# A change to a kernel

A Trainium2 kernel in Tile. Each change is traced through the code before it is run; then its result is given, and at the end why.

## The inputs

From the reference program:

~~~python
kernel_name = 'mk_gnn_preln_d1_gnn_r8_719f78'
~~~

The reference program's inputs, by name, type and shape:

~~~text
x: float32 [12500, 128]
src: int32 [212500]
dst: int32 [212500]
edge_attr_128: float32 [212500, 128]
edge_weight1: float32 [212500, 1]
L0_gnn_Wq: float32 [128, 128]
L0_gnn_bq: float32 [128]
L0_gnn_Wk: float32 [128, 128]
L0_gnn_bk: float32 [128]
L0_gnn_Wv: float32 [128, 128]
L0_gnn_bv: float32 [128]
L0_gnn_Wo: float32 [128, 128]
L0_gnn_bo: float32 [128]
L0_gnn_lam: float32 []
~~~

## The kernel

This version passes the check below. Parts that the changes do not touch are left out, as marked.

~~~python
from contextlib import ExitStack
import numpy as np
import concourse.bass as bass
import concourse.tile as tile
from concourse import mybir
from concourse._compat import with_exitstack
F32 = mybir.dt.float32
BF = mybir.dt.bfloat16
FR = mybir.dt.float32r
I32 = mybir.dt.int32
AF = mybir.ActivationFunctionType
ALU = mybir.AluOpType
AX = mybir.AxisListType
PSUM = bass.MemoryType.PSUM
DRAM = bass.MemoryType.DRAM
P = 128
# ... lines 17 to 21 left out
FAR = 1e30
NS = 4
W = 512
STEP = 3132
OFF = 49
GIVEN = (("ident", P), ("col", 8), ("win", 13), ("gather", 96), ("marked", P), ("spread", NS * P))
NGIVEN = sum(n for _, n in GIVEN)
NFIRST = sum(n for _, n in GIVEN[:3])
def base(c):
    return (482 * c) >> 4
def fixed_tables(edges):
    chunks = -(-edges // (NS * W))
    rows = chunks * W // P
# ... lines 35 to 38 left out
    first = STEP * s + base((r - s * rows) // (W // P)) - OFF
    pre = STEP - base(chunks - 1)
    one = np.ones((P, 1))
# ... lines 42 to 47 left out
    parts = [p == c, np.concatenate(col, 1), first - 1, gather.reshape(P, -1),
# ... lines 49 to 51 left out
def tile_sorted_path(ctx: ExitStack, tc: tile.TileContext, flag, tables, x, src, dst, edge_attr, edge_weight,
                     Wq, bq, Wk, bk, Wv, bv, Wo, bo, lam, out):
    nc = tc.nc
    N, F = x.shape
    E = src.shape[0]
    NJ = W // P
    NC = -(-E // (NS * W))
    Q = NC * W
    RS = Q // P
    NR = NS * RS
# ... lines 62 to 70 stand in the diff
    NB = -(-N // P)
    NREST = N - (NB - 1) * P
    NQB = -(-NLOC // P)
    NROWS = STEP * (NS - 1) + NQB * P
    EDGE = 32
    OVER = NLOC - STEP
    LEAD = STEP - base(NC - 1)
    FEND = STEP - LEAD
    NFIN = -(-(FEND - OFF) // P)
    FIN0 = FEND - NFIN * P
    TAIL = N - (STEP * (NS - 1) - OFF + FEND)
    assert OVER == 2 * OFF and 0 <= FIN0 <= OFF and LEAD + OVER == P and 0 < TAIL <= P
    NSTAT = NS * NFIN + NS
    SN = STEP * (NS - 1) + FEND + P
# ... lines 85 to 91 stand in the diff
    qp_tab = dram.tile([NQB * P, NS, 2 * F], F32, name="qp_tab")
    dl_tab = dram.tile([1 + NR, P], BF, name="dl_tab")
    far_tab = dram.tile([1 + NR, P], F32, name="far_tab")
    att_tab = dram.tile([1 + NR, P], F32, name="att_tab")
    wT = consts.tile([P, 4, F], F32, name="wT")
    bk_c = consts.tile([P, 1], F32, name="bk_c")
    bv_c = consts.tile([P, 1], F32, name="bv_c")
    bq_c = consts.tile([P, 1], F32, name="bq_c")
# ... lines 100 to 106 stand in the diff
    given = consts.tile([P, NGIVEN], F32, name="given")
    view, o = {}, 0
    for name, n in GIVEN:
        view[name] = given[:, o:o + n]
        o += n
    assert o == NGIVEN
    ident, win = view["ident"], view["win"]
    row, row_pre, row_neg, row_pre_neg, eps, ones, off_c = (view["col"][:, i:i + 1] for i in range(7))
    gather = view["gather"].rearrange("p (i c) -> p i c", i=3)
# ... lines 116 to 121 stand in the diff
            r0 = s * STEP + k * P
            nc.sync.dma_start(q[:, s, :], q_tab[r0:r0 + P, :])
        return [
            lambda: nc.vector.tensor_add(q, q, bq_r[:, None, :].to_broadcast([P, NS, F])),
            lambda: nc.scalar.copy(parts[:, :, 0, :], q),
# ... lines 127 to 129 left out
    def q_parts():
        return work.tile([P, NS, 2, F], FR, name="qw")
    class Step:
# ... lines 133 to 176 left out
        def raw_stats(self, s):
            qs = self.qs[s] if self.c >= 0 else self.pre
            if s == 0:
                ns = self.raw_n = NS if self.c >= 0 else 1
                self.raw_mean = work.tile([P, NS * NJ, 2], F32, name="raw_mean")
                self.raw_inv = work.tile([P, NS * NJ, 1], F32, name="raw_inv")
            raw = work.tile([P, NJ, 6], F32, name="raw")
            for j in range(NJ):
                nc.vector.bn_stats(raw[:, j, :], qs[:, j, :])
            for j in range(NJ):
                nc.vector.bn_aggr(self.raw_mean[:, s * NJ + j, :], raw[:, j, :])
        def raw_root(self):
            n = self.raw_n * NJ
            nc.scalar.activation(self.raw_inv[:, :n], self.raw_mean[:, :n, 1:2], AF.Sqrt, bias=eps)
        def raw_norm(self, s):
            qs = self.qs[s] if self.c >= 0 else self.pre
            if s == 0:
                n = self.raw_n * NJ
                nc.vector.reciprocal(self.raw_inv[:, :n], self.raw_inv[:, :n])
            for j in range(NJ):
                i = s * NJ + j
                nc.vector.tensor_scalar(qs[:, j, :], qs[:, j, :], self.raw_mean[:, i, 0:1],
                                        self.raw_inv[:, i, :], op0=ALU.subtract, op1=ALU.mult)
        def load_window(self):
            self.qw = q_parts()
            nc.sync.dma_start(self.qw.bitcast(F32).rearrange("p s i f -> p (s i f)"),
                              qp_tab[self.b0:self.b0 + P].rearrange("r s f -> r (s f)"))
        def load_edges(self):
            self.make_sources()
            self.load_features(*range(NS))
# ... lines 207 to 224 stand in the diff
                    assert here < P
                    nc.sync.dma_start(ea[:here, 0, :], edge_attr[e0:E, :])
                    nc.sync.dma_start(ea[here:, 0, :], edge_attr[:P - here, :])
                else:
                    nc.sync.dma_start(ea[:, :n, :],
                                      edge_attr[e0:e0 + w, :].rearrange("(j p) f -> p j f", p=P))
        def load_tables(self):
            c = self.c
            w = W if c >= 0 else P
            self.dl = work.tile([P, NS, W], BF, name="dl")
            self.far_all = work.tile([P, W], F32, name="far")
            self.att_all = work.tile([P, W], F32, name="att")
            def rows(t):
                if c < 0:
                    return t[:NR].rearrange("(s r) p -> s r p", s=NS)[:, 0, :]
                return t[1:].rearrange("(s r) p -> s (r p)", s=NS)[:, c * W:c * W + w]
            nc.sync.dma_start(self.dl[:, :, :w], rows(dl_tab)[None].to_broadcast([P, NS, w]))
            for to, t in ((self.far_all, far_tab), (self.att_all, att_tab)):
                nc.sync.dma_start(to[:, :w], rows(t)[:, None, :].to_broadcast([NS, 32, w]))
        def one_hot(self, h):
            if self.chunk is None:
                w = W if self.c >= 0 else P
                self.hot[h] = work.tile([P, 2, W], FR, name="hot")
                hot, dl = self.hot[h][:, :, :w], self.dl[:, 2 * h:2 * h + 2, :w]
                if h not in ON_ACT:
                    nc.vector.tensor_scalar(hot, dl, row if self.c >= 0 else row_pre, None,
                                            op0=ALU.is_equal)
                else:
                    nc.scalar.activation(dl, dl, AF.Abs, bias=row_neg if self.c >= 0 else row_pre_neg)
                    nc.scalar.activation(hot, dl, AF.Relu, bias=ones, scale=-1.0)
        def turn(self, u, t):
            t_ps = ps.tile([P, NJ, P], F32, name="tp")
            for i, (s, j) in enumerate(self.units[u]):
                nc.tensor.transpose(t_ps[:, i, :], t[s][:, self.j0 + j, :], ident)
            return t_ps
        def turn_ea(self, u):
            n = len(self.units[u])
            t_ps = self.turn(u, self.ea)
            self.eT[u] = work.tile([P, NJ, P], F32, name="eT")
            nc.scalar.copy(self.eT[u][:, :n], t_ps[:, :n])
        def turn_qs(self, u):
# ... lines 266 to 275 stand in the diff
            n = len(self.units[u])
            k_ps = ps1.tile([P, NJ, P], F32, name="k_ps")
            nc.tensor.matmul(k_ps[:, :n], wT[:, 1, :], self.eT[u][:, :n], start=True, stop=True)
            self.k[u] = work.tile([P, NJ, P], F32, name="k")
            nc.scalar.activation(self.k[u][:, :n], k_ps[:, :n], AF.Identity, bias=bk_c)
        def far_q(self, u):
            self.d_ps[u] = ps.tile([P, NJ, P], F32, name="qd")
            n, o = self.n, self.j0 * P
            for a, (s, j) in enumerate(self.units[u]):
                if j:
                    continue
                for i in range(2):
                    nc.tensor.matmul(self.d_ps[u][:, a:a + n], self.qw[:, s, i, :],
                                     self.hot[s // 2][:, s % 2, o:o + self.w],
                                     start=(i == 0), stop=(i == 1))
        def products(self, u):
            n = len(self.units[u])
            prod = prods.tile([P, 3, NJ, P], F32, name="prod")
            k, qs, qd = (t[u][:, :n] for t in (self.k, self.qsT, self.d_ps))
            nc.vector.tensor_mul(prod[:, 0, :n], k, qs)
            nc.vector.tensor_mul(prod[:, 1, :n], k, qd)
            nc.vector.tensor_mul(prod[:, 2, :n], qs, qd)
            for a, (s, j) in enumerate(self.units[u]):
                if j == 0:
                    self.prod[s] = prod[:, :, a:a + self.n]
        def logits(self):
            w = self.w
            self.l_ps = ps1.tile([P, W], F32, name="l_ps")
            for i in range(3):
# ... lines 305 to 335 stand in the diff
                if before is not None:
                    first = (before.den if t is self.den else before.num)[:n, before.w - 1:before.w]
                nc.vector.tensor_tensor_scan(t[:n, :w], keep, add, first, op0=ALU.mult, op1=ALU.add)
        def turn_sums(self, t):
            n = self.rows
            b_ps = ps1.tile([P, NJ, P], F32, name="misc")
            for j in range(self.n):
                nc.tensor.transpose(b_ps[:, j, :n], t[:n, j * P:(j + 1) * P], ident[:n, :n])
            tT = late.tile([P, NJ, P], F32, name="tT")
            nc.scalar.copy(tT[:, :self.n, :n], b_ps[:, :self.n, :n])
            self.turned.append(tT)
        def marks(self):
            ns, n = self.ns, self.n
            self.pick = late.tile([P, NS, NJ, P], F32, name="pick", bufs=1)
            at_end = last[:, self.c, :ns, self.j0:self.j0 + n]
            nc.vector.tensor_tensor(self.pick[:, :ns, :n, :],
                                    marked[:, None, None, :].to_broadcast([P, ns, n, P]),
                                    at_end[:, :, :, None].to_broadcast([P, ns, n, P]), op=ALU.is_equal)
        def ends(self):
            self.n_ps = n_ps = ps1.tile([P, NS, P], F32, name="misc")
            for i, tT in enumerate(self.turned):
# ... lines 357 to 359 left out
                                         tT[:, j, 32 * s:32 * s + 32], self.pick[:, s, j, :],
                                         start=(j == 0), stop=(j == self.n - 1))
        def keep_ends(self):
            here = table[:self.rows, :, EDGE + self.b0:EDGE + self.b0 + P]
# ... lines 364 to 390 stand in the diff
            if g < NT2:
                xg[g] = node.tile([P, G, F], F32, name="xg", bufs=4)
                b0, b1 = g * G, min((g + 1) * G, NB - 1)
                if b1 == NB - 1:
                    nc.gpsimd.memset(xg[g][:, NB - 1 - b0, :], 0.0)
                nc.sync.dma_start(xg[g][:, :b1 - b0, :],
                                  x[b0 * P:b1 * P, :].rearrange("(b p) f -> p b f", p=P))
# ... lines 398 to 403 stand in the diff
        w_in = small.tile([P, 3, F], F32, name="f_w_in")
        fill = small.tile([4, P], F32, name="fill")
        nc.gpsimd.memset(fill, 1.0)
        att_flat = att_tab.rearrange("r p -> (r p)")
        past = att_flat[P + E:].rearrange("(a b) -> a b", a=4)
        nc.sync.dma_start(past, fill[:, :past.shape[1]])
        nc.sync.dma_start(att_flat[None, :P], fill[:1, :])
        weight = edge_weight.rearrange("e o -> (e o)")
        other = small.tile([1, 1], I32, name="other")
        nc.vector.tensor_scalar(other, lam_sb, 1.0, None, op0=ALU.not_equal)
        power = nc.values_load(other[0:1, 0:1])
        with tc.If(power > 0) as is_one:
# ... lines 416 to 422 stand in the diff
            nc.gpsimd.tensor_tensor(wt, wt, lam_all.to_broadcast([P, JE + 1]), op=ALU.pow)
            nc.sync.dma_start(att_flat[P:P + JE * P].rearrange("(p j) -> p j", p=P), wt[:, :JE])
            nc.sync.dma_start(att_flat[P + JE * P:P + E].rearrange("(p j) -> p j", j=1),
                              wt[:E - JE * P, JE:])
        with is_one.Else():
            nc.sync.dma_start(att_flat[P:P + E].rearrange("(a b) -> a b", a=500),
                              weight.rearrange("(a b) -> a b", a=500))
        node_ps = head.enter_context(tc.tile_pool(name="f_node_ps", bufs=2, space=PSUM))
        prep_ps = head.enter_context(tc.tile_pool(name="f_prep_ps", bufs=2, space=PSUM))
        def turn_weight(i, w_in):
            w_ps = prep_ps.tile([P, 4, P], F32, name="f_t_ps")
            nc.tensor.transpose(w_ps[:, 0, :], w_in, ident)
            nc.scalar.copy(wT[:, i, :], w_ps[:, 0, :])
        def turned(t, planes):
            t_ps = prep_ps.tile([P, 4, P], F32, name="f_t_ps")
            for i, g in enumerate(planes):
# ... lines 439 to 493 stand in the diff
                m_ps = turned(mark, range(g0, g0 + ng))
                r = g0 * P
                while r < (g0 + ng) * P:
                    s = r // RS
                    r2 = min((s + 1) * RS, (g0 + ng) * P)
                    nc.scalar.copy(
                        last[:, (r - s * RS) // NJ:(r2 - s * RS) // NJ, s, :],
                        m_ps[:, r - g0 * P:r2 - g0 * P].rearrange("p (c j) -> p c j", j=NJ))
                    r = r2
            def check_order():
# ... lines 504 to 512 stand in the diff
                nc.vector.scalar_tensor_tensor(bad, outer, 1.0, bad, op0=ALU.is_lt, op1=ALU.add)
                most = small.tile([P, 1], F32, name="most")
                nc.vector.tensor_reduce(most, bad.rearrange("q g i -> q (g i)"), AX.X, ALU.max)
                nc.vector.tensor_add(worst, worst, most)
                long = small.tile([NS - 1, 1], F32, name="long")
                nc.vector.tensor_tensor(long, cut[:, 0:1], cut[:, 1:2], op=ALU.is_equal)
                nc.vector.tensor_add(worst[:NS - 1, :], worst[:NS - 1, :], long)
                sum_ps = prep_ps.tile([P, 4, P], F32, name="f_t_ps")
                nc.tensor.matmul(sum_ps[:1, 0, :1], worst, ones, start=True, stop=True)
                nc.vector.tensor_copy(flag, sum_ps[:1, 0, :1])
            loc = gap = mark = None
            cut = small.tile([NS - 1, 2], I32, name="f_cut")
            parts0 = q_parts()
            def load_more():
                nc.sync.dma_start(given[:, NFIRST:], tables[:, NFIRST:])
                for j, w in enumerate((Wk, Wv, Wo)):
# ... lines 529 to 540 left out
            def load_cut():
                for i in range(2):
                    ends = dst[i * P:i * P + (NS - 1) * Q].rearrange("(s e) -> s e", e=Q)
# ... lines 544 to 556 left out
            def keep_stats():
                t_ps = prep_ps.tile([P, 4, P], F32, name="f_t_ps")
                for i in range(2):
                    nc.tensor.transpose(t_ps[:NB, i, :], stats_all[:, i, :], ident)
                flat = small.tile([P, 2, P], F32, name="flat")
                nc.scalar.copy(flat[:NB], t_ps[:NB, :2, :])
                nc.sync.dma_start(st_tab[:, OFF:OFF + NB * P].rearrange("i (b p) -> b i p", p=P),
                                  flat[:NB])
# ... lines 565 to 571 stand in the diff
                at_time(SPOT_AT + j, lambda j=j: spots(4 * j))
            at_time(5, load_cut)
            at_time(6, places)
            at_time(8, steps_up)
            for i in range(GATHER_AT, NH + 3):
                at_time(i, lambda: gathers(PER))
            at_time(NH + 3, lambda: gathers(len(nodes_todo)))
            at_time(6, lambda: start[0].load_features(*range(NS)))
            for s in range(NS):
                at_time(11 + 2 * s, lambda s=s: start[1].load_features(s))
                if s < NS - 1 and RAW > 1:
                    at_time(19 + 2 * s, lambda s=s: start[2].load_features(s))
            at_time(10, mark_ends, lambda: nc.scalar.copy(marked, view["marked"]))
            for j in range(3):
                at_time(9 + j, lambda j=j: turn_weight(j + 1, w_in[:, j, :]))
# ... lines 587 to 592 stand in the diff
            def split_first():
                nonlocal split0
                split0 = split_q(0, parts0)
            at_time(23, split_first)
            for j in range(4):
                at_time(25 + (j + 1) // 2, lambda j=j: split0[j]())
            pre, one, *_ = start
            at_time(RAW_AT, lambda: pre.raw_stats(0))
            at_time(RAW_AT + 1, pre.raw_root, lambda: pre.raw_norm(0))
            for s in range(NS):
                at_time(RAW_AT + 1 + s, lambda s=s: one.raw_stats(s))
            at_time(RAW_AT + 5, one.raw_root)
            for s in range(2):
                at_time(RAW_AT + 6 + s, lambda s=s: one.raw_norm(s))
            at_time(NH + 4, keep_stats)
            stats_all = small.tile([P, 2, NB], F32, name="stats_all")
            mean, hs, hT, h_ps, q_ps, qg = {}, {}, {}, {}, {}, {}
            for i in range(NH + 5):
# ... lines 611 to 615 left out
                if 2 <= i <= NH + 1:
                    k = i - 2
                    hs[k] = node.tile([P, H, F], F32, name="f_h", bufs=3)
                    for b in range(min(H, NB - k * H)):
# ... lines 620 to 625 left out
                        else:
                            eng = nc.gpsimd if who == "P" else nc.vector
                            eng.tensor_scalar(h, xb, mean[n // G][:, n % G, 0:1],
                                              stats_all[:, 0, n:n + 1], op0=ALU.subtract, op1=ALU.mult)
                if 3 <= i <= NH + 2:
# ... lines 631 to 635 left out
                    hT[k] = node.tile([P, H, P], F32, name="f_hT")
# ... lines 637 to 669 left out
    late = ctx.enter_context(tc.tile_pool(name="f_late", bufs=2))
    ps = ctx.enter_context(tc.tile_pool(name="f_ps", bufs=2, space=PSUM))
    ps1 = ctx.enter_context(tc.tile_pool(name="f_ps1", bufs=1, space=PSUM))
# ... lines 673 to 678 left out
    def load_stats():
# ... lines 680 to 687 left out
        def turn():
            t_ps = ps1.tile([P, 2, P], F32, name="fin")
# ... lines 690 to 693 left out
    def nodes_out(parts, queues=(nc.sync,)):
# ... lines 695 to 708 left out
        def turn(hn):
# ... lines 710 to 712 left out
            hT = work.tile([P, NS, P], F32, name="hT", bufs=1)
# ... lines 714 to 719 left out
        def weigh():
            s_ps = ps1.tile([P, NS, P], F32, name="fin")
            for b, (_, _, _, rs, _) in enumerate(parts):
                for i, (s, r) in enumerate(rs):
# ... lines 724 to 726 left out
        def project():
            o_ps = ps1.tile([P, NS, F], F32, name="fin")
            for b in range(nb):
                nc.tensor.matmul(o_ps[:, b, :], v[:, b, :], wT[:, 3, :], start=True, stop=True)
            return lambda: finish(o_ps)
        def finish(o_ps):
            y = work.tile([P, NS, F], F32, name="hn", bufs=1)
            nc.vector.tensor_add(y, o_ps, bo_r[:, None, :].to_broadcast([P, nb, F]))
            nc.vector.scalar_tensor_tensor(y, y, SLOPE, y, op0=ALU.mult, op1=ALU.max)
            nc.vector.tensor_add(y, y, xb)
# ... lines 737 to 743 stand in the diff
        for n in cuts.get(c, (NJ,)):
            jobs.append((c, j, n))
            j += n
    NT = len(jobs)
# ... lines 748 to 762 stand in the diff
            if callable(more):
                later.insert(0, more)
    def open_step(t):
        nonlocal next_q
        while next_q < NQB and base(min(max(jobs[t][0], 0) + 4, NC - 1)) + P > next_q * P:
            later.extend(split_q(next_q, work.tile([P, NS, 2, F], FR, name="parts", bufs=1)))
            next_q += 1
# ... lines 770 to 778 stand in the diff
        steps[t] = Step(c, j0, n, steps[jobs.index((c, 0, cuts[c][0]))] if j0 else None)
        steps[t].load()
    def finish_nodes(done):
        nonlocal next_fin
        while next_fin < NFIN and FIN0 + (next_fin + 1) * P <= done:
            c0 = FIN0 + next_fin * P
            r = late.tile([P, P], F32, name="ratio", bufs=1)
            blocks = []
            for s in range(NS):
                n0 = s * STEP - OFF + c0
                lo = max(-n0, 0)
                skip = lo if s == 0 or next_fin else OVER - c0
                blocks.append((n0, (lo, P), (skip, P), [(s, r[:, :])], s * NFIN + next_fin))
# ... lines 792 to 799 stand in the diff
        if step.c >= 0 and step.n_ps is not None:
            step.keep_ends()
            step.n_ps = None
            kept = next(t for t in steps if steps[t] is step) + 1
            finish_nodes(base(jobs[kept][0]) if kept < NT else NLOC)
    with tc.manual_schedule(engines={mybir.EngineType.PE, mybir.EngineType.DVE,
                                     mybir.EngineType.Activation,
                                     mybir.EngineType.Pool}):
        before = late.tile([P, P], F32, name="before", bufs=1)
        after = late.tile([P, P], F32, name="after", bufs=1)
        nc.gpsimd.memset(before, 0.0)
        open_step(0)
        later.extend(load_stats())
        steps[0].one_hot(0)
        steps[0].one_hot(1)
        steps[0].turn_ea(0)
        steps[0].turn_qs(0)
        pending = None
        rest = []
        for t in range(NT + 2):
            now, old, older, oldest = (steps.get(t - i) for i in range(4))
            if t + 1 < NT:
                open_step(t + 1)
            coming = steps.get(t + 1)
            short = t > RAW and (now is None or now.n < NJ)
            for s in range(NS):
                if s == 0 and oldest is not None:
                    keep(oldest)
# ... lines 828 to 833 stand in the diff
                    nxt.turn_qs(s2)
                if here:
                    now.far_q(s)
                if pending is not None:
                    pending[0].products(pending[1])
                pending = (now, s) if here else None
                if s == 2 and coming is not None and coming.n == NJ:
                    coming.one_hot(0)
                if s == 3 and coming is not None and coming.n < NJ:
                    coming.one_hot(0)
                    coming.one_hot(1)
                if s == 0 and now is not None and now.n == NJ:
# ... lines 846 to 853 stand in the diff
                              keep=lambda: keep(older))
                for name in (SHORT if short else LONG)[s].split():
                    if name in do:
                        do[name]()
                for f in early.get((t, s), ()):
                    f()
                run_later()
            if t == NT - 5:
                ratio(after, -LEAD, P)
                blocks = [(s * STEP - OFF - LEAD, (0, P), (0, P), [(s - 1, before), (s, after)],
                           NS * NFIN + s - 1)
                          for s in range(1, NS)]
                blocks.append(((NS - 1) * STEP - OFF + FEND, (0, TAIL), (0, TAIL), [(NS - 1, before)],
# ... lines 867 to 879 left out
def tile_general_path(ctx: ExitStack, tc: tile.TileContext, x, src, dst, edge_attr,
                              edge_weight, Wq, bq, Wk, bk, Wv, bv, Wo, bo, lam, out):
    nc = tc.nc
    N, F = x.shape
    E = src.shape[0]
    NH = -(-N // P)
    NREST = N - (NH - 1) * P
    NPART, NFIN = 14, 7
    assert F == P and NH % NPART == 0 and NH % NFIN == 0
    J = E // P
    EREST = E - J * P
    B = 4
    assert J % B == 0 and 0 < EREST < P
    C = 16
    SB = P * C
    NS = -(-E // (4 * SB))
    Q = NS * SB
    R = 32
    LOG, ATT, DST = 24, 24, 25
    consts = ctx.enter_context(tc.tile_pool(name="consts", bufs=1))
    dram = ctx.enter_context(tc.tile_pool(name="dram", bufs=1, space=DRAM))
# ... lines 901 to 905 left out
    ident = consts.tile([P, P], F32, name="ident")
    nc.vector.tensor_scalar(ident, jp, 0.0, None, op0=ALU.is_equal)
# ... lines 908 to 910 left out
    nc.vector.tensor_scalar(ident_hi, ident, float(P), None, op0=ALU.mult)
# ... lines 912 to 915 left out
    slots = consts.tile([P, P], BF, name="slots")
    nc.gpsimd.iota(slots, pattern=[[1, P]], base=0, channel_multiplier=0,
                   allow_small_or_imprecise_dtypes=True)
# ... lines 919 to 930 left out
    for lo in range(0, NH, NPART):
        hi = min(lo + NPART, NH - 1)
# ... lines 933 to 945 left out
    with tc.tile_pool(name="wload", bufs=2) as wload, \
            tc.tile_pool(name="wps", bufs=2, space=PSUM) as wps:
        for w, to in ((Wq, wqv[:, 0, :]), (Wv, wqv[:, 1, :]), (Wk, wk), (Wo, wo)):
# ... lines 949 to 953 left out
    edges = tc.alloc_tile_pool(name="edges", bufs=1)
# ... lines 955 to 959 left out
    att = edges.tile([P, J + 1], F32, name="att")
# ... lines 961 to 963 left out
    with tc.tile_pool(name="prep", bufs=1) as prep:
# ... lines 965 to 977 left out
        lam_sb = prep.tile([P, 1], F32, name="lam_sb")
# ... lines 979 to 993 left out
    with tc.tile_pool(name="node", bufs=2) as node, \
            tc.tile_pool(name="node_ps", bufs=2, space=PSUM) as node_ps, \
            tc.tile_pool(name="hist", bufs=4) as hist, \
            tc.tile_pool(name="hist_ps", bufs=1, space=PSUM) as hist_ps:
        for lo in range(0, NH, NPART):
# ... lines 999 to 1007 left out
            for i in range(NPART):
# ... lines 1009 to 1013 left out
                hT = node.tile([P, P], F32, name="hT", bufs=3)
# ... lines 1015 to 1034 left out
        before = hist.tile([P, 1], F32, name="before", bufs=1)
        nc.vector.tensor_copy(before, before_ps)
        nc.vector.tensor_scalar(end, upto, before, None, op0=ALU.add)
# ... lines 1038 to 1050 left out
    with tc.tile_pool(name="work", bufs=3) as work, \
            tc.tile_pool(name="tables", bufs=3) as tables, \
            tc.tile_pool(name="edge_ps", bufs=1, space=PSUM) as edge_ps:
        whole = edge_attr[:J * P, :].rearrange("(p j) f -> p j f", p=P)
        table = start
        for j, nb, p in groups:
            ea = work.tile([P, B, F], F32, name="ea", bufs=4)
# ... lines 1058 to 1083 left out
            at = work.tile([P, 2, B], F32, name="at")
            for b in range(nb):
                nc.tensor.matmul(first_ps[:p, b, :], loT[:, b, :p], table, start=True, stop=True)
                nc.vector.tensor_add(nexts[:, b, :], table, added_ps[:, b, :])
                table = nexts[:, b, :]
                same = work.tile([P, P], F32, name="same", bufs=2)
# ... lines 1090 to 1114 left out
            line = work.tile([P, B, R], F32, name="line")
# ... lines 1116 to 1128 left out
    W = 512
    NB = W // P
    lists = ordered.rearrange("(g s e c) r -> s e g (c r)", g=4, s=NS, e=P)
    kept = states.rearrange("(g s e c) r -> s e g c r", g=4, s=NS, e=P)
    with tc.tile_pool(name="scan", bufs=2) as scan, \
            tc.tile_pool(name="scan_ps", bufs=2, space=PSUM) as scan_ps, \
            tc.tile_pool(name="back_ps", bufs=2, space=PSUM) as back_ps:
        last_d, last_m, last_den, last_num = None, None, None, None
        for s in range(NS):
            ls = scan.tile([P, 4, C, R], F32, name="ls", bufs=3)
            nc.sync.dma_start(ls.rearrange("p g c r -> p g (c r)"), lists[s])
            for c0 in range(0, C, NB):
# ... lines 1141 to 1166 left out
                far = scan.tile([P, W], F32, name="far")
# ... lines 1168 to 1172 left out
                keep = scan.tile([P, W], F32, name="keep")
# ... lines 1174 to 1179 left out
                den = scan.tile([P, W], F32, name="den")
                num = scan.tile([P, W], F32, name="num")
# ... lines 1182 to 1188 left out
                for i, t in enumerate((m[:, 1:], den, num)):
                    t_ps = back_ps.tile([P, NB, 4, R], F32, name="t_ps")
# ... lines 1191 to 1196 left out
    with tc.tile_pool(name="ends", bufs=1) as ends, \
            tc.tile_pool(name="fin", bufs=2) as fin, \
            tc.tile_pool(name="fin_ps", bufs=2, space=PSUM) as fin_ps:
# ... lines 1200 to 1202 left out
        some = ends.tile([P, NH], F32, name="some")
        nc.vector.tensor_scalar(some, degree, 0.0, None, op0=ALU.is_gt)
# ... lines 1205 to 1213 left out
        rows = to_rows(ends, spot, [P, 4, NH], "rows")
        for lo in range(0, NH, NFIN):
# ... lines 1216 to 1222 left out
            top = fin.tile([P, NFIN, LOG], F32, name="top")
# ... lines 1224 to 1231 left out
            sums = fin.tile([P, 2, NFIN, LOG], F32, name="sums")
# ... lines 1233 to 1257 left out
            for i in range(0, NFIN, B):
# ... lines 1259 to 1262 left out
                hT = fin.tile([P, B, P], F32, name="hT")
# ... lines 1264 to 1273 left out
            hi = min(lo + NFIN, NH - 1)
# ... lines 1275 to 1277 left out
def kernel_body(tc: tile.TileContext, tables, *args):
    with tc.tile_pool(name="flag", bufs=1) as pool:
# ... lines 1280 to 1287 left out
def kernel(**inputs):
# ... lines 1289 to 1296 left out
    args.append(nc.dram_tensor("tables_dram", (P, NGIVEN), F32, kind="ExternalInput").ap())
    for name in _INS:
        a = _np.ascontiguousarray(inputs[name])
        arrays[f"in_{name}_dram"] = a
        args.append(nc.dram_tensor(f"in_{name}_dram", a.shape, _mybir.dt.from_np(a.dtype), kind="ExternalInput").ap())
    for i, (shape, dtype) in enumerate(_OUTS):
        dt = _mybir.dt.from_np(_np.dtype(dtype))
        args.append(nc.dram_tensor(f"out_{i}_dram", shape, dt, kind="ExternalOutput").ap())
# ... lines 1305 to 1309 left out
~~~

## The check

Each version is built for the chip and then run in the instruction-level simulator with its race detector on. The run must end, and the outputs must be finite and agree with the reference within bounds. A version can fail by a data race, a semaphore race, a deadlock, NaN or inf, wrong values, a read of memory that it has not written, or a refusal by the build. The simulator fills memory that was never written with NaN and refuses most reads of bytes that still belong to an earlier tile. Tile gives a tile its slot at its first write; tiles of one tag take their slots in the order in which the code first writes them, while other ready work may be reordered; a deadlock over slots is found when the kernel is built.

## Change 1, to the kernel above

~~~diff
--- before.py
+++ after.py
@@ -62,9 +62,10 @@
     NG = NR // P
     ON_ACT = (1,)
     PAD = 1000000
-    RAW = 2
-    GATHER_AT, POOL_TO, PER, RAW_AT, SPOT_AT = 9, 7, 2, 20, 4
+    RAW = 3
+    BUFS, GATHER_AT, POOL_TO, PER, RAW_AT, SPOT_AT, CLEAR_AT = 15, 1, 7, 2, 22, 3, 16
     NORM_BY, LATE_BY = ("VAVP", "VAPP"), ("VAVA", "VAVA")
+    NFS = 1 + RAW * NJ
     G, H = 8, 4
     assert NR == NG * P and dict(GIVEN)['win'] == NG and NS * Q - E < Q
     NLOC = base(NC - 1) + P
@@ -85,7 +86,7 @@
     assert NSTAT <= P and SN >= OFF + NB * P
     consts = ctx.enter_context(tc.tile_pool(name="f_consts", bufs=1))
     dram = ctx.enter_context(tc.tile_pool(name="f_dram", bufs=1, space=DRAM))
-    edge = ctx.enter_context(tc.tile_pool(name="f_edge", bufs=8))
+    edge = ctx.enter_context(tc.tile_pool(name="f_edge", bufs=BUFS))
     work = ctx.enter_context(tc.tile_pool(name="f_work", bufs=2))
     q_tab = dram.tile([NROWS, F], F32, name="q_tab")
     st_tab = dram.tile([2, SN], F32, name="st_tab")
@@ -100,7 +101,7 @@
     bq_r = consts.tile([P, F], F32, name="bq_r")
     bo_r = consts.tile([P, F], F32, name="bo_r")
     spot = consts.tile([P, NR], I32, name="spot")
-    first_spot = consts.tile([P, NS, 1 + RAW * NJ], I32, name="first_spot")
+    first_spot = consts.tile([P, NS, NFS], I32, name="first_spot")
     last = consts.tile([P, NC, NS, NJ], BF, name="last")
     table = consts.tile([P, 2, EDGE + NQB * P], F32, name="table")
     stat = consts.tile([P, 2, NSTAT], F32, name="stat")
@@ -116,6 +117,9 @@
     spread = view["spread"].rearrange("p (s f) -> p s f", s=NS)
     marked = consts.tile([P, P], BF, name="marked")
     later = []
+    def spare(c):
+        n = EDGE + NQB * P
+        return table[:, 1, n - 2 * NS * F:] if c < 0 else table[:, 0, n - NS * W:]
     def split_q(k, parts):
         q = work.tile([P, NS, F], F32, name="sq", bufs=1)
         for s in range(NS):
@@ -207,18 +211,22 @@
             self.load_nodes()
         def make_sources(self):
             if self.c < 0:
-                self.pre = edge.tile([P, NS, F], F32, name="qs_pre", bufs=1)
+                self.pre = spare(-1)[:, :NS * F].rearrange("p (s f) -> p s f", s=NS)
+            if 2 <= self.c < RAW:
+                room = spare(self.c).rearrange("p (s j f) -> p s j f", s=NS, j=NJ)
             for s in range(NS):
-                self.qs[s] = (edge.tile([P, NJ, F], F32, name="qs") if self.c >= 0 else
-                              self.pre[:, s:s + 1, :])
+                if self.c < 0:
+                    self.qs[s] = self.pre[:, s:s + 1, :]
+                else:
+                    self.qs[s] = room[:, s] if 2 <= self.c < RAW else edge.tile([P, NJ, F], F32, name="qs")
         def load_features(self, *streams):
             n = NJ if self.c >= 0 else 1
             w = n * P
             for s in streams:
                 if self.c >= 0:
-                    self.ea[s] = ea = edge.tile([P, NJ, F], F32, name="ea", bufs=7)
+                    self.ea[s] = ea = edge.tile([P, NJ, F], F32, name="ea", bufs=6)
                 else:
-                    self.ea[s] = ea = edge.tile([P, 1, F], F32, name="ea_pre", bufs=NS)
+                    self.ea[s] = ea = spare(-1)[:, None, (NS + s) * F:(NS + s + 1) * F]
                 e0 = self.e0[s]
                 here = min(w, E - e0)
                 if here < w:
@@ -266,10 +274,18 @@
             n = len(self.units[u])
             t_ps = self.turn(u, self.qs)
             if self.raw:
-                h = work.tile([P, NJ, P], F32, name="hT", bufs=1)
-                nc.scalar.activation(h[:, :n], t_ps[:, :n], AF.Relu)
+                self.h = work.tile([P, NJ, P], F32, name="hT", bufs=1)
+                nc.scalar.activation(self.h[:, :n], t_ps[:, :n], AF.Relu)
+            else:
+                self.bias_qs(u, t_ps)
+        def project_qs(self, u):
+            if self.raw:
+                n = len(self.units[u])
                 t_ps = ps1.tile([P, NJ, P], F32, name="misc")
-                nc.tensor.matmul(t_ps[:, :n], wT[:, 0, :], h[:, :n], start=True, stop=True)
+                nc.tensor.matmul(t_ps[:, :n], wT[:, 0, :], self.h[:, :n], start=True, stop=True)
+                self.bias_qs(u, t_ps)
+        def bias_qs(self, u, t_ps):
+            n = len(self.units[u])
             self.qsT[u] = work.tile([P, NJ, P], F32, name="qsT", bufs=3)
             nc.scalar.activation(self.qsT[u][:, :n], t_ps[:, :n], AF.Identity, bias=bq_c)
         def keys(self, u):
@@ -305,31 +321,33 @@
                 for s in range(self.ns):
                     nc.tensor.matmul(self.l_ps[32 * s:32 * s + 32, :w], gather[:, i, :],
                                      self.prod[s][:, i], start=(i == 0), stop=(i == 2))
-        def maxima(self, before):
-            w, n = self.w, self.rows
-            self.top = top = late.tile([P, W + 1], F32, name="top")
-            first = -FAR
+        def carry(self, before, copy):
+            self.top = late.tile([P, W + 1], F32, name="top")
             if before is None:
-                nc.vector.memset(top[:, 0:1], -FAR)
+                nc.vector.memset(self.top[:, 0:1], -FAR)
             else:
-                first = before.top[:n, before.w:before.w + 1]
-                nc.scalar.copy(top[:n, 0:1], first)
+                n = self.rows
+                copy(self.top[:n, 0:1], before.top[:n, before.w:before.w + 1])
+        def maxima(self):
+            w, n, top = self.w, self.rows, self.top
+            first = top[:n, 0:1]
             nc.vector.tensor_tensor_scan(top[:n, 1:w + 1], self.l_ps[:n, :w], self.far[:n, :w], first,
                                          op0=ALU.max, op1=ALU.add)
             self.keep = late.tile([P, W], F32, name="keep")
             self.e = late.tile([P, W], F32, name="e")
             nc.vector.tensor_sub(self.keep[:n, :w], self.l_ps[:n, :w], top[:n, :w])
-        def exps(self):
+        def grown(self):
             e, keep = self.e[:self.rows, :self.w], self.keep[:self.rows, :self.w]
             nc.scalar.activation(e, keep, AF.Relu, scale=-1.0)
             nc.scalar.activation(e, e, AF.Exp, scale=-SCALE)
+        def shrunk(self):
+            keep = self.keep[:self.rows, :self.w]
             nc.scalar.activation(keep, keep, AF.Relu)
             nc.scalar.activation(keep, keep, AF.Exp, scale=-SCALE)
         def sums(self, before):
             n, w = self.rows, self.w
             e, keep, att = (t[:n, :w] for t in (self.e, self.keep, self.att))
-            self.den = late.tile([P, W], F32, name="den")
-            self.num = late.tile([P, W], F32, name="num")
+            self.den, self.num = self.e, self.att
             nc.vector.tensor_mul(att, e, att)
             for t, add in ((self.den, e), (self.num, att)):
                 first = 0.0
@@ -364,27 +382,31 @@
             nc.vector.tensor_add(here, here, self.n_ps[:self.rows, 0:2, :])
     GF = E // (P * P)
     RF = E // P - GF * P
-    assert GF == NG - 1
-    def natural(t, to, shift=0, eng=nc.sync):
-        eng.dma_start(to[:, :GF, :],
-                      t[shift:shift + GF * P * P].rearrange("(g q p) -> q g p", q=P, p=P))
-        e0 = GF * P * P + shift
-        eng.dma_start(to[:RF, GF, :], t[e0:e0 + RF * P].rearrange("(q p) -> q p", p=P))
+    assert GF == NG - 1 and E % P
+    def natural(t, to, more=0):
+        nc.sync.dma_start(to[:, :GF, :], bass.AP(tensor=t.tensor, offset=t.offset,
+                                                 ap=[[P, P], [P * P, GF], [1, P + more]]))
+        e0 = GF * P * P
+        nc.sync.dma_start(to[:RF, GF, :], bass.AP(tensor=t.tensor, offset=t.offset + e0,
+                                                  ap=[[P, RF], [1, P + more]]))
         e0 += RF * P
-        eng.dma_start(to[RF:RF + 1, GF, :E - e0], t[None, e0:E])
+        nc.sync.dma_start(to[RF:RF + 1, GF, :E - e0], t[None, e0:E])
     NH = -(-NB // H)
     NT2 = -(-NB // G)
     start = [Step(c, 0, NJ if c >= 0 else 1) for c in range(-1, RAW)]
     with ExitStack() as head:
         node = head.enter_context(tc.tile_pool(name="f_node", bufs=2))
         small = head.enter_context(tc.tile_pool(name="f_small", bufs=1))
-        prep = head.enter_context(tc.tile_pool(name="f_prep", bufs=1))
+        room = table.rearrange("p i c -> p (i c)")
+        n_edges = NG * P
+        assert 3 * n_edges + NG <= room.shape[1]
+        def plane(i):
+            return room[:, i * n_edges:(i + 1) * n_edges].rearrange("p (g q) -> p g q", g=NG)
         lam_sb = small.tile([1, 1], F32, name="f_lam")
-        nc.sync.dma_start(lam_sb, lam[None, :])
         wq_in = small.tile([P, F], F32, name="wq_in")
+        nc.scalar.dma_start(given[:, :NFIRST], tables[:, :NFIRST])
         nc.scalar.dma_start(wq_in, Wq)
-        nc.scalar.dma_start(given[:, :NFIRST], tables[:, :NFIRST])
-        s_i = prep.tile([P, NG, P], I32, name="t0")
+        s_i = plane(0).bitcast(I32)
         nc.gpsimd.memset(s_i[:, GF, :], 0)
         xg = {}
         def load_x(g):
@@ -398,6 +420,16 @@
                 if b1 == NB - 1:
                     nc.sync.dma_start(xg[g][:NREST, NB - 1 - b0, :], x[b1 * P:, :])
         load_x(0)
+        nc.sync.dma_start(lam_sb, lam[None, :])
+        first_rows = small.tile([NS * NFS, P], I32, name="first_rows")
+        edges_of = [(0, 1, src[:P].rearrange("(k p) -> k p", p=P)),
+                    (1, NFS, src[:(NFS - 1) * P].rearrange("(k p) -> k p", p=P))]
+        for s, n in ((1, NS - 2), (NS - 1, 1)):
+            of = src[s * Q - P:s * Q - P + NFS * P][None] if n == 1 else (
+                src[s * Q - P:(s + n) * Q - P].rearrange("(s e) -> s e", e=Q)[:, :NFS * P])
+            edges_of.append((s * NFS, (s + n) * NFS, of.rearrange("s (k p) -> s k p", p=P)))
+        for lo, hi, rows in edges_of:
+            nc.scalar.dma_start(first_rows[lo:hi], rows)
         natural(src, s_i)
         load_x(1)
         load_x(2)
@@ -416,7 +448,7 @@
             JE = E // P
             lam_all = small.tile([P, 1], F32, name="lam_all")
             nc.sync.dma_start(lam_all, lam[None, :].to_broadcast([P, 1]))
-            wt = prep.tile([P, JE + 1], F32, name="t1")
+            wt = room[:, n_edges:n_edges + JE + 1]
             nc.vector.memset(wt[:, JE:], 1.0)
             nc.sync.dma_start(wt[:, :JE], weight[:JE * P].rearrange("(p j) -> p j", p=P))
             nc.sync.dma_start(wt[:E - JE * P, JE:], weight[JE * P:].rearrange("(p j) -> p j", j=1))
@@ -439,55 +471,52 @@
                 nc.tensor.transpose(t_ps[:, i, :], t[:, g, :], ident)
             return t_ps.rearrange("p g q -> p (g q)")
         with tc.manual_schedule():
+            first_f = small.tile([NS * NFS, P], F32, name="first_f")
+            nc.vector.tensor_copy(first_f, first_rows)
+            t_ps = prep_ps.tile([P, 4, P], F32, name="f_t_ps")
+            nc.tensor.transpose(t_ps[:, 0, :NS * NFS], first_f, ident[:NS * NFS, :NS * NFS])
+            nc.vector.tensor_copy(first_spot.rearrange("p s k -> p (s k)"), t_ps[:, 0, :NS * NFS])
             turn_weight(0, wq_in)
-            d_i = prep.tile([P, NG, P], I32, name="t2")
-            n_i = prep.tile([P, NG, P], I32, name="t3")
+            d_i = room[:, 2 * n_edges:3 * n_edges + NG].rearrange("p (g q) -> p g q", g=NG).bitcast(I32)
             nc.gpsimd.memset(d_i[:, GF, :], PAD)
-            nc.gpsimd.memset(n_i[:, GF, :], PAD)
             zero = small.tile([P, F], F32, name="zero")
             nc.gpsimd.memset(zero, 0.0)
             none = small.tile([1, P], F32, name="none")
             nc.gpsimd.memset(none, -FAR)
             nowhere = small.tile([1, P], BF, name="nowhere")
             nc.gpsimd.memset(nowhere, 0.0)
-            nc.gpsimd.memset(table, 0.0)
-            s_f = prep.tile([P, NG, P], F32, name="t1")
-            loc_b = prep.tile([P, NG, P], BF, name="loc_b")
+            s_f = plane(1)
+            outer = small.tile([P, NG, 3], F32, name="outer")
+            loc_b = small.tile([P, NG, P], BF, name="loc_b")
             worst = small.tile([P, 1], F32, name="worst")
             def spots(g0):
                 if g0 == 0:
                     nc.scalar.copy(s_f, s_i)
-                    t_ps = turned(s_f, [max(s * RS - 1, 0) // P for s in range(NS)])
-                    for s in range(NS):
-                        r0 = s * RS - max(s * RS - 1, 0) // P * P
-                        o = s * P + r0
-                        lo = 1 if s == 0 else 0
-                        nc.scalar.copy(first_spot[:, s, lo:], t_ps[:, o - 1 + lo:o + RAW * NJ])
-                        if s == 0:
-                            nc.scalar.copy(first_spot[:, s, 0:1], t_ps[:, 0:1])
                 planes = range(g0, min(g0 + 4, NG))
                 w = len(planes) * P
                 nc.scalar.activation(spot[:, g0 * P:g0 * P + w], turned(s_f, planes)[:, :w],
                                      AF.Identity, bias=off_c)
             def places():
                 nonlocal loc
-                loc = prep.tile([P, NG, P], F32, name="t0")
-                nc.vector.tensor_tensor(loc, d_i, win[:, :, None].to_broadcast([P, NG, P]),
+                loc = plane(0)
+                nc.vector.tensor_tensor(loc, d_i[:, :, :P], win[:, :, None].to_broadcast([P, NG, P]),
                                         op=ALU.subtract)
                 nc.scalar.copy(loc_b, loc)
+                for i, t in enumerate((0, P - 1, (E - 1) % P)):
+                    nc.vector.tensor_copy(outer[:, :, i], loc[:, :, t])
                 nc.sync.dma_start(dl_tab[0:1, :], nowhere)
                 nc.sync.dma_start(dl_tab[1:].rearrange("(g q) p -> q g p", q=P), loc_b)
             def steps_up():
                 nonlocal gap
-                gap = prep.tile([P, NG, P], F32, name="t1")
-                nc.vector.tensor_tensor(gap, n_i, d_i, op=ALU.subtract)
-                far = prep.tile([P, NG, P], F32, name="t2")
+                gap = plane(1)
+                nc.vector.tensor_tensor(gap, d_i[:, :, 1:], d_i[:, :, :P], op=ALU.subtract)
+                far = plane(2)
                 nc.vector.tensor_scalar(far, gap, 1.0, -FAR, op0=ALU.min, op1=ALU.mult)
                 nc.sync.dma_start(far_tab[0:1, :], none)
                 nc.sync.dma_start(far_tab[1:].rearrange("(g q) p -> q g p", q=P), far)
             def mark_ends():
                 nonlocal mark
-                mark = prep.tile([P, NG, P], F32, name="t3")
+                mark = loc
                 nc.vector.scalar_tensor_tensor(mark, gap, 0.0, loc, op0=ALU.not_equal, op1=ALU.mult)
             def turn_marks(g0):
                 ng = min(4, NG - g0)
@@ -504,9 +533,6 @@
                 nc.vector.tensor_reduce(worst, gap.rearrange("q g p -> q (g p)"), AX.X, ALU.min)
                 nc.vector.tensor_scalar(worst, worst, 0.0, None, op0=ALU.is_lt)
             def check_places():
-                outer = small.tile([P, NG, 3], F32, name="outer")
-                for i, t in enumerate((0, P - 1, (E - 1) % P)):
-                    nc.vector.tensor_copy(outer[:, :, i], loc[:, :, t])
                 bad = small.tile([P, NG, 3], F32, name="bad")
                 nc.vector.tensor_scalar(bad, outer, float(P), None, op0=ALU.is_gt)
                 nc.vector.scalar_tensor_tensor(bad, outer, PAD / 2.0, bad, op0=ALU.is_lt, op1=ALU.mult)
@@ -565,7 +591,7 @@
             todo = {i: [] for i in range(NH + 5)}
             def at_time(i, *fs):
                 todo[i].extend(fs)
-            at_time(1, lambda: (natural(dst, d_i), natural(dst, n_i, 1)))
+            at_time(1, lambda: natural(dst, d_i, 1))
             at_time(4, load_more)
             at_time(3, load_zeros)
             for j in range(4):
@@ -587,6 +613,11 @@
             for j in range(0, NG, 4):
                 at_time(12 + j // 4, lambda j=j: turn_marks(j))
             at_time(12, check_order)
+            def clear():
+                for i in range(2):
+                    w = EDGE + NQB * P - (2 * NS * F if i else NS * W if RAW > 2 else 0)
+                    nc.gpsimd.memset(table[:, i, :w], 0.0)
+            at_time(CLEAR_AT, clear)
             at_time(13, first_tables)
             at_time(14, check_places)
             split0 = None
@@ -737,7 +768,7 @@
             for b, (n0, _, (lo, hi), *_) in enumerate(parts):
                 queues[b % len(queues)].dma_start(out[n0 + lo:n0 + hi, :], y[lo:hi, b, :])
         return [load, norm, weigh, project]
-    cuts = {NC - 1: (1, 2, 1)}
+    cuts = {NC - 1: (2, 1, 1)}
     jobs = [(-1, 0, 1)]
     for c in range(NC):
         j = 0
@@ -748,15 +779,20 @@
     steps = {}
     next_q = 1
     next_fin = 0
-    one, two = start[1], start[-1]
-    early = {(0, 0): [lambda: one.raw_norm(2)], (0, 1): [lambda: one.raw_norm(3)]}
-    if RAW > 1:
-        for t, s, f in ((0, 0, lambda: two.raw_stats(0)), (0, 1, lambda: two.raw_stats(1)),
-                        (0, 2, lambda: two.raw_stats(2)), (0, 3, lambda: two.raw_stats(3)),
-                        (1, 0, two.raw_root), (1, 1, lambda: two.raw_norm(0)),
-                        (1, 2, lambda: two.raw_norm(1)), (1, 3, lambda: two.raw_norm(2)),
-                        (2, 0, lambda: two.raw_norm(3))):
-            early.setdefault((t, s), []).append(f)
+    early = {}
+    def at_slot(t, s, f):
+        early.setdefault((t, s), []).append(f)
+    at_slot(2, 0, lambda: nc.vector.memset(spare(-1), 0.0))
+    for s in range(2, NS):
+        at_slot(0, s - 2, lambda s=s: start[1].raw_norm(s))
+    for k in range(2, 1 + RAW):
+        it = start[k]
+        for s in range(NS):
+            at_slot(k - 2, s, lambda it=it, s=s: it.raw_stats(s))
+            at_slot(k - (s < NS - 1), (s + 1) % NS, lambda it=it, s=s: it.raw_norm(s))
+        at_slot(k - 1, 0, it.raw_root)
+        if k > 2:
+            at_slot(k + 1, 0, lambda k=k: nc.vector.memset(spare(k - 1), 0.0))
     def run_later():
         if later:
             more = later.pop(0)()
@@ -770,9 +806,9 @@
         c, j0, n = jobs[t]
         if t <= RAW:
             steps[t] = start[t]
-            if t == RAW and t > 1:
+            if t > 1:
                 steps[t].load_window()
-                steps[t].load_features(NS - 1)
+                steps[t].load_features(*range(NS - 1 if t == 2 else 0, NS))
                 steps[t].load_tables()
                 steps[t].cut_tables()
             return
@@ -792,8 +828,8 @@
             load, norm, *rest = nodes_out(blocks)
             later.extend([load, norm, lambda r=r, c0=c0: ratio(r, c0, P)] + rest)
             next_fin += 1
-    LONG = ("den marks", "logits num", "maxima exps ends", "sums")
-    SHORT = ("den marks", "logits num maxima", "exps ends", "sums keep")
+    LONG = ("den marks carry", "logits num", "maxima grown shrunk ends", "sums")
+    SHORT = ("den marks", "logits num carry maxima", "grown shrunk ends", "sums keep")
     kept = 0
     def keep(step):
         nonlocal kept
@@ -828,6 +864,7 @@
                 here = now is not None and s < len(now.units)
                 if here:
                     now.keys(s)
+                    now.project_qs(s)
                 nxt, s2 = (now, s + 1) if now is not None and s + 1 < len(now.units) else (coming, 0)
                 if nxt is not None and s2 not in nxt.eT:
                     nxt.turn_ea(s2)
@@ -846,8 +883,10 @@
                     now.one_hot(1)
                 do = {}
                 if old is not None:
-                    do.update(logits=old.logits, maxima=lambda: old.maxima(steps.get(t - 2)),
-                              exps=old.exps, sums=lambda: old.sums(steps.get(t - 2)))
+                    do.update(logits=old.logits, maxima=old.maxima,
+                              carry=lambda: old.carry(steps.get(t - 2), nc.vector.tensor_copy if short else
+                                                      nc.scalar.copy),
+                              grown=old.grown, shrunk=old.shrunk, sums=lambda: old.sums(steps.get(t - 2)))
                 if older is not None and older.c >= 0:
                     do.update(den=lambda: older.turn_sums(older.den), marks=older.marks,
                               num=lambda: older.turn_sums(older.num), ends=older.ends,
~~~

### Trace

1. The hunks in order.
- Constants: RAW 2→3, GATHER_AT 9→1, RAW_AT 22, SPOT_AT 3, CLEAR_AT 16, NFS = 13.
- Pool `f_edge`: bufs 8→15, so `qs` has 15 slots.
- `first_spot` takes width NFS. `spare(c)` lends parts of `table`.
- `make_sources`/`load_features`: chunk -1 and the `qs` of chunk 2 live in `table`. Tag `ea` goes from 7 to 6 slots and `ea_pre` disappears.
- `turn_qs` is split, with `project_qs` and `bias_qs`.
- `carry`, `maxima`, `grown`, `shrunk`; `den`/`num` become `e`/`att`.
- `natural` reads 129 columns for `dst`; most of pool `f_prep` becomes planes of `table`.
- `first_rows` is loaded directly and transposed into `first_spot`.
- `outer` is saved in `places`, `mark` overwrites `loc`, and `clear` runs at 16.
- Cuts become (2,1,1); the `early` slots and `open_step` are rewritten; the schedule strings follow.

2. Sizes. OVER = 98 gives NLOC = 3230, base(NC-1) = 3102, NC = 104, Q = 53248, RS = 416, NR = 1664, NG = 13, NQB = 26. `table` is [128, 2, 3360], so `room` has 6720 columns. The planes are 0..1664, 1664..3328 and 3328..4992, with `d_i` at 3328..5005. The assert 3*1664+13 = 5005 holds.

3. Does `spare(-1)` touch a plane? It is `table[:, 1, 2336:3360]`, flat 5696..6720, above 5005. It does not. `spare(2)` is `table[:, 0, 1312:3360]`, flat 1312..3360, over parts of all three planes. Gathers start at trip 1, two per trip; if one gather is one 128-row block in chunk order, chunk 2 follows 4+32 = 36 gathers, thus trip 19. The plane readers end with `turn_marks` at 12..15. The gather body is left out, so the order inside it cannot be confirmed further.

4. Is `table` zero where `keep_ends` adds? `clear` covers row 0 up to 1312 and row 1 up to 2336. Slot (2,0) clears `spare(-1)` and slot (4,0) clears `spare(2)`. Step 3 (chunk 2) makes its last `turn_qs` at t=3, ahead of (4,0), and early `keep_ends` calls write columns near 32. This closes.

5. `natural(dst, d_i, 1)`: the last full plane reads up to index 11*16384+127*128+128 = 196608, below GF*P*P+RF*P, and `assert ... E % P` leaves at least one element after the RF rows. The unfilled columns hold PAD from `memset(d_i[:, GF, :], PAD)`, so the successor of the final edge is PAD, as `n_i` gave. `far = plane(2)` overwrites `d_i` only after `gap` reads it. Closed.

6. `mark = loc` destroys `loc`; `check_places` reads `outer`, copied in `places` before that. `s_f` in plane 1 is read through trip 6 and `gap` is written at 8. Closed.

7. `first_rows`: 1+12 rows for stream 0, then 13 per stream from s*Q-128, together 52. `first_f` is transposed from 52 partitions into 52 columns of `t_ps` and copied to I32. Row k of stream s equals the former `s*RS-1+k`. Closed.

8. `self.h` has one slot. Trip s runs `now.project_qs(s)` before `nxt.turn_qs(...)`, so each `h` is consumed before the next write. `carry` creates `top` before `maxima` in both schedule strings. The scan now writes over its own second input element by element at identical addresses. `att` of step t lives until `sums` of step t+1; its slot is next needed for `sums` of step t+2, one iteration later, so the two slots suffice.

9. Do six `ea` slots suffice before the loop? The pre-loop writes are still `at_time(11 + 2 * s, lambda s=s: start[1].load_features(s))` and, for s < NS-1, `at_time(19 + 2 * s, lambda s=s: start[2].load_features(s))`. start[0] no longer uses the tag. First writes occur at 11, 13, 15, 17 (chunk 0, streams 0..3), 19, 21 (chunk 1, streams 0 and 1) and 23 (chunk 1, stream 2). That is seven tiles. The old count of seven matched `bufs=7`; the new one is `bufs=6`, and `open_step` still loads just stream 3 for t == 2, so the seventh remains in the head.

10. When is the first slot freed? Chunk 0 stream 0 is read only by `turn_ea(0)` of step 1. `steps[0].turn_ea(0)` reads step 0. At t=0, s=0, step 0 has one unit, so `nxt, s2` is `(coming, 0)` and `nxt.turn_ea(s2)` is that reader. It stands on TensorE behind all the head's TensorE work.

11. Does head work depend on anything behind the seventh DMA? It is an `nc.sync.dma_start` at trip 23. Registered later for the same trip is `at_time(23, split_first)`, whose `split_q(0, parts0)` issues `nc.sync.dma_start(q[:, s, :], q_tab[...])`. At trip 25 `split0[0]` runs `nc.vector.tensor_add(q, q, bq_r...)` and at trip 26 the next lambda runs `nc.scalar.copy(parts...)`. Under `with tc.manual_schedule():`, with no engine list, the code order holds. The later manual block names PE, DVE, Activation and Pool but not SP, which suggests that the bare form includes SP.

12. The wait cycle. The seventh `ea` DMA waits for the slot; the `q` loads stand behind it on the sync queue; the DVE add waits for `q`; ScalarE waits for the add. `at_time(NH + 4, keep_stats)` and trips through NH+4 exist. After trip 25 ScalarE still owes head work, such as `one.raw_root` at RAW_AT+5 = 27 and the `flat` copy of `keep_stats`, then `turn_ea`'s copy for step 0. TensorE needs `tp` (two slots): step 0's `turn_ea` and `turn_qs` fill both, and step 1's `turn_ea(0)` needs ScalarE's copy to free one. ScalarE is stopped at `parts`. So the reader that frees the slot can never run: a closed cycle.

13. Could the cycle be escaped? Only if SP were reordered in the head so that `q` loads pass the slot-waiting DMA. The bare `manual_schedule()` body is not printed, and this is the one doubt. Space does not decide it: `f_edge` grows 14 KiB less 2+2+2 KiB, while `f_late` loses two 2 KiB tags of two slots, 8 KiB; these balance, and the head loses its `f_prep` planes.

14. Weighing. Table aliasing (steps 3, 4) is the broadest change but closes by program order as far as printed. The shortage of one `ea` slot is a plain count, seven against six, with a traced cycle through sync, DVE/ScalarE and TensorE. It would be found at build, before any value is computed. The forecast is a deadlock.

Verdict before the run: it deadlocks (chance of passing: 27 in 100).

### Result

The version deadlocked.

~~~text
DeadlockException: Deadlock detected!
Tile ea_1128 (needed by I-1129, InstDMACopy from kernel.py::237) is waiting for a slot of tag 'ea' (without tag= or offset=, a tile's tag is its name) of pool 'f_edge' (bufs=6); all of that tag's slots are held by ea_1044, ea_611, ea_698, ea_812, ea_892, ea_967.
Tile far_1453 (needed by I-1456, InstDMACopy from kernel.py::251) is waiting for a slot of tag 'far' (without tag= or offset=, a tile's tag is its name) of pool 'f_work' (bufs=2); all of that tag's slots are held by far_708, far_714.
Tile att_1454 (needed by I-1457, InstDMACopy from kernel.py::251) is waiting for a slot of tag 'att' (without tag= or offset=, a tile's tag is its name) of pool 'f_work' (bufs=2); all of that tag's slots are held by att_709, att_715.
Tile dl_1669 (needed by I-1672, InstDMACopy from kernel.py::249) is waiting for a slot of tag 'dl' (without tag= or offset=, a tile's tag is its name) of pool 'f_work' (bufs=2); all of that tag's slots are held by dl_1452, dl_713.
If the tiles on a line above must be live at the same time, raise bufs= for their tag or give some of them another tag.
  line 1344, in kernel: with _tile.TileContext(nc) as tc:
~~~

## Trying a fix

Trace steps 9 to 12 found this fault: ea_1128 is the seventh head tile, for `start[2].load_features(2)` at trip 23, against bufs=6 and six held tiles from ea_611 to ea_1044. The far, att and dl lines follow from it. A repair must keep six loads in the head and leave the rest to `open_step`.

~~~diff
--- before.py
+++ after.py
@@ -606,5 +606,5 @@
             for s in range(NS):
                 at_time(11 + 2 * s, lambda s=s: start[1].load_features(s))
-                if s < NS - 1 and RAW > 1:
+                if s < NS - 2 and RAW > 1:
                     at_time(19 + 2 * s, lambda s=s: start[2].load_features(s))
             at_time(10, mark_ends, lambda: nc.scalar.copy(marked, view["marked"]))
@@ -809,5 +809,5 @@
             if t > 1:
                 steps[t].load_window()
-                steps[t].load_features(*range(NS - 1 if t == 2 else 0, NS))
+                steps[t].load_features(*range(NS - 2 if t == 2 else 0, NS))
                 steps[t].load_tables()
                 steps[t].cut_tables()
~~~

The head now writes four `ea` tiles of chunk 0 and two of chunk 1, six for six slots. Streams 2 and 3 of chunk 1 load at t=1, after their slots' readers at t=0 and early t=1, and are themselves read at t=2. Space is unchanged. The later release of `att`, now also `num`, and the lending of `table` remain risks that the deadlock could have hidden, but both appear closed by order. Chance of passing: 77 in 100.

The patched version passed the check.

The pass confirms that six head loads fit six slots, and that the far, att and dl waits were consequences; it does not isolate the order inside the head, and the patched version was not run on a chip. The patch cures the fault for the check. It gives up one early load, chunk 1's stream 2. "A repair must keep six loads in the head" is too strong: `bufs=7` on `ea` is another place, but it takes 2 KiB more per partition, which must be freed elsewhere.

## Why change 1 failed

The deciding rule, from the check's text and the message, is that a tile takes its slot at its first write and, when all of its tag's slots are held, waits for an earlier holder. Before the change, the tag had `bufs=7` for the same seven head loads, so none of them waited for a reader in the main loop.

On a chip. The build stops while the instructions are being ordered, so no program exists and nothing reaches a chip.

The trace in hindsight. Steps 9 and 10 decided it, and their count and their reader hold.

False: step 9, "start[0] no longer uses the tag"; start[0] used `ea_pre`, not `ea`, before the change too. Step 8, att's slot "is next needed for `sums` of step t+2"; it is needed already by the `load_tables` DMA of that step. Step 7's formula `s*RS-1+k` gives -1 for stream 0 at k = 0; both versions take row 0 there, so its conclusion stands.

Step 12 is unproved in its detail, and step 10's placing of the reader "behind all the head's TensorE work" assumes that the two blocks are chained. dl_1452 holds a slot, so likely both `one_hot` calls of step 0 were ordered, which sits badly with "ScalarE is stopped at `parts`" if the two blocks are chained. If they are not chained, step 0's first transpose may instead wait for PSUM that the unfinished head still holds. Step 11's guess that the bare `manual_schedule()` orders SP is borne out by the deadlock, since step 13's escape, `q` loads that pass the slot-waiting DMA, did not happen; the pass of the patched version alone does not settle it. Step 3 rested on left-out gather code; the pass fits it but does not show its ordering.

To carry over. When a change lowers `bufs` of a tag, adds tiles to it or moves their first writes or readers, count every tile of that tag first-written before the first reader that frees a slot can be ordered, including loads in an earlier scheduled block.
